# A change to a kernel

A Trainium2 kernel in Tile. Each change is traced through the code before it is run; then its result is given, and at the end why.

## The inputs

From the reference program:

~~~python
kernel_name = 'mk_adj_resnorm_d2_adj_512_b98d68'
def setup_inputs(seed: int = 0):
    np.random.seed(seed)
    _w = jnp.asarray
    def _rec_inputs():
        import jax
        import jax.numpy as jnp
        _gk = jax.random.key(seed)
        x = -0.0002928 + 1 * jax.random.normal(jax.random.fold_in(_gk, 1), (32, 512, 512), jnp.float32)
        _a = jax.random.bernoulli(jax.random.fold_in(_gk, 2), 0.0625, (512, 512))
        _a = jnp.logical_or(_a, jnp.swapaxes(_a, -1, -2))
        _a = jnp.logical_or(_a, jnp.eye(512, dtype=bool))
        _af = _a.astype(jnp.float32)
        adj = _af
        return x, adj
    x, adj = _rec_inputs()
    def _L0_gnn_setup():
        import jax, jax.numpy as jnp
        import numpy as np
        B, N, D = (4, 2048, 512)
        H, HD = (8, 64)
        key = jax.random.key(seed)
        ks = jax.random.split(key, 6)
        x = jax.random.normal(ks[0], (B, N, D), dtype=jnp.float32)
        adj = (jax.random.uniform(ks[1], (N, N)) < 0.1).astype(jnp.float32)
        adj = jnp.maximum(adj, jnp.eye(N, dtype=jnp.float32))
        s = 0.02
        Wq = jax.random.normal(ks[2], (D, H * HD), dtype=jnp.float32) * s
        Wk = jax.random.normal(ks[3], (D, H * HD), dtype=jnp.float32) * s
        Wv = jax.random.normal(ks[4], (D, H * HD), dtype=jnp.float32) * s
        bq = jnp.zeros((H * HD,), dtype=jnp.float32)
        bk = jnp.zeros((H * HD,), dtype=jnp.float32)
        bv = jnp.zeros((H * HD,), dtype=jnp.float32)
        return {'x': x, 'adj': adj, 'Wq': Wq, 'bq': bq, 'Wk': Wk, 'bk': bk, 'Wv': Wv, 'bv': bv}
    _L0_gnn_all = _L0_gnn_setup()
    _L0_gnn_in = {k: v for k, v in _L0_gnn_all.items() if k in ('Wq', 'bq', 'Wk', 'bk', 'Wv', 'bv', )}
    del _L0_gnn_all
    def _L1_gnn_setup():
        import jax, jax.numpy as jnp
        import numpy as np
        B, N, D, O = (8, 4096, 512, 512)
        key = jax.random.key(seed)
        k1, k2, k3, k4 = jax.random.split(key, 4)
        x = jax.random.normal(k1, (B, N, D), dtype=jnp.float32)
        adj = jax.random.uniform(k2, (N, N), dtype=jnp.float32)
        weight = jax.random.normal(k3, (D, O), dtype=jnp.float32) * 0.02
        bias = jax.random.normal(k4, (O,), dtype=jnp.float32) * 0.02
        return {'x': x, 'adj': adj, 'weight': weight, 'bias': bias}
    _L1_gnn_all = _L1_gnn_setup()
    _L1_gnn_in = {k: v for k, v in _L1_gnn_all.items() if k in ('weight', 'bias', )}
    del _L1_gnn_all
    return {
        "x": x,
        "adj": adj,
        "L0_gnn_Wq": _L0_gnn_in["Wq"],
        "L0_gnn_bq": _L0_gnn_in["bq"],
        "L0_gnn_Wk": _L0_gnn_in["Wk"],
        "L0_gnn_bk": _L0_gnn_in["bk"],
        "L0_gnn_Wv": _L0_gnn_in["Wv"],
        "L0_gnn_bv": _L0_gnn_in["bv"],
        "L1_gnn_weight": _L1_gnn_in["weight"],
        "L1_gnn_bias": _L1_gnn_in["bias"],
    }
~~~

## The kernel

This version passes the check below. Parts that the changes do not touch are left out, as marked.

~~~python
from contextlib import ExitStack
import concourse.bass as bass
import concourse.tile as tile
from concourse import mybir
from concourse.masks import make_identity
from concourse._compat import with_exitstack
FP = mybir.dt.float32
FR = mybir.dt.float32r
I32 = mybir.dt.int32
U8 = mybir.dt.uint8
AF = mybir.ActivationFunctionType
ALU = mybir.AluOpType
AX = mybir.AxisListType
EPS = 1e-5
# ... lines 15 to 25 stand in the diff
BOUND = 1.0e20
def load_row(nc, pool, v, name):
    t = pool.tile([P, v.shape[0]], FP, name=name)
    nc.sync.dma_start(t, bass.AP(tensor=v.tensor, offset=v.offset, ap=[[0, P], [1, v.shape[0]]]))
    return t
def load_col(nc, pool, v, name):
    t = pool.tile([P, v.shape[0] // P], FP, name=name)
    nc.sync.dma_start(t, v.rearrange("(c p) -> p c", p=P))
    return t
def load_weight(pool, w, name, queue):
    t = pool.tile([P, w.shape[0] // P, w.shape[1]], FP, name=name)
# ... lines 37 to 39 left out
def general_kernel(ctx: ExitStack, tc, x, adj, Wq, bq, Wk, bk, Wv, bv, W1, b1, out):
    nc = tc.nc
    B, N, D = x.shape
    H = Wq.shape[1] // HD
    NB, DB = N // P, D // P
    root = float(HD) ** 0.5
    consts = ctx.enter_context(tc.tile_pool(name="g_consts", bufs=1))
    work = ctx.enter_context(tc.tile_pool(name="g_work", bufs=1))
    psum = ctx.enter_context(tc.tile_pool(name="g_psum", bufs=1, space=bass.MemoryType.PSUM))
    ident = consts.tile([P, P], FP, name="g_ident")
# ... lines 50 to 52 left out
    wq = load_weight(consts, Wq, "g_wq", nc.scalar)
    wk = load_weight(consts, Wk, "g_wk", nc.sync)
    wv = load_weight(consts, Wv, "g_wv", nc.scalar)
    w1 = load_weight(consts, W1, "g_w1", nc.scalar)
    bq_c = load_col(nc, consts, bq, "g_bq")
    bk_c = load_col(nc, consts, bk, "g_bk")
    bv_r = load_row(nc, consts, bv, "g_bv")
    b1_r = load_row(nc, consts, b1, "g_b1")
    adj_s = consts.tile([P, NB, N], FP, name="g_adj")
# ... lines 62 to 64 left out
    def transpose(dst, src):
        for c in range(NB):
            pt = psum.tile([P, NB, P], FP, name="g_pt")
            for m in range(NB):
                nc.tensor.transpose(pt[:, m, :], src[:, c, m * P:(m + 1) * P], ident)
            nc.vector.tensor_copy(dst[:, :, c * P:(c + 1) * P], pt)
    def product(dst, left, right, bias=None, col=None):
# ... lines 72 to 94 left out
    adjT = consts.tile([P, NB, N], FP, name="g_adjT")
    transpose(adjT, adj_s)
    with tc.For_i(0, B, 1) as b:
# ... lines 98 to 104 left out
        product(q, wq, flip, col=bq_c)
        product(k, wk, flip, col=bk_c)
        product(v, flip, wv, bias=bv_r)
# ... lines 108 to 139 left out
        product(z, y, w1)
        nc.vector.tensor_add(rows, rows, z)
        norm(rows)
        nc.sync.dma_start(out[bass.ds(b, 1)].rearrange("o (c p) d -> p (o c) d", p=P), rows)
def gnn_resnorm_kernel(tc, *args):
    nc = tc.nc
    with tc.tile_pool(name="verdict", bufs=1) as keep:
        verdict = keep.tile([1, 1], I32, name="verdict")
        fast_kernel(tc, verdict, *args)
        amiss = nc.values_load(verdict[0:1, 0:1], min_val=0, max_val=1,
# ... lines 150 to 155 stand in the diff
    B, N, D = x.shape
    H = Wq.shape[1] // HD
# ... lines 158 to 164 stand in the diff
    psum = ctx.enter_context(tc.tile_pool(name="psum", bufs=1, space=bass.MemoryType.PSUM))
    passing = ctx.enter_context(tc.tile_pool(name="passing", bufs=2, space=bass.MemoryType.DRAM))
# ... lines 167 to 181 stand in the diff
            place_squares(IN[b, d], x[b], d)
    def place_squares(t, rows, d):
# ... lines 184 to 209 stand in the diff
    nc.gpsimd.memset(ones, 1.0)
    eps = consts.tile([P, 1], FP, name="eps")
    nc.gpsimd.memset(eps, EPS)
    zero = consts.tile([P, 1], FP, name="zero")
    nc.gpsimd.memset(zero, 0.0)
    watched = consts.tile([P, 2, NB, GROUP], FP, name="watched")
    nc.gpsimd.memset(watched, 0.0)
    adjT = consts.tile([P, NB, N], FR, name="adjT")
    inexact = consts.tile([P, NB], FP, name="inexact")
    gap = consts.tile([P, NB, N], U8, name="gap")
    def adjacency(c):
        turned = work.tile([P, N], FP, name="attT")
        nc.vector.transpose(turned, adj_s[:, c, :, :].rearrange("p j f -> p (j f)"))
# ... lines 223 to 319 stand in the diff
            RSTD[b + which] = work.tile([P, 2 * NB], FP, name="rstd", bufs=3)
            SHIFT[b + which] = work.tile([P, 2 * NB], FP, name="shift", bufs=3)
        st = work.tile([P, nc.vector.BN_STATS_DIM], FP, name="bnst")
        nc.vector.bn_stats(st, X[b][:, c, :])
        nc.vector.bn_aggr(STAT[b + which][:, which * NB + c, :], st)
    def square_root(t, slots):
        nc.scalar.activation(RSTD[t][:, slots], STAT[t][:, slots, 1], AF.Sqrt, bias=eps)
    def invert_root(t, slots):
        rstd = RSTD[t][:, slots]
        nc.vector.reciprocal(rstd, rstd)
        nc.vector.scalar_tensor_tensor(SHIFT[t][:, slots], STAT[t][:, slots, 0], -1.0, rstd,
                                       op0=ALU.mult, op1=ALU.mult)
    def normalise(t, slot):
# ... lines 333 to 433 stand in the diff
        later = []
        for hp in range(g * PAIRS, (g + 1) * PAIRS):
            for j in range(NB):
                e = E[b, hp, j] = work.tile([P, 2, N], FP, name="e", bufs=8)
# ... lines 438 to 444 stand in the diff
                                                   op0=ALU.mult, op1=ALU.add)
                nc.scalar.activation(e, e, AF.Exp, scale=1.0 / root)
            added = [(add_exponentials, b, hp, j) for j in range(1, NB)]
            if hp % PAIRS:
                later = added
            else:
                run(added)
        return later
    def add_exponentials(b, hp, j):
        if j == 1:
            ES[b, hp] = work.tile([P, 2, N], FP, name="es", bufs=PAIRS)
        nc.gpsimd.tensor_add(ES[b, hp], ES[b, hp] if j > 1 else E[b, hp, 0], E[b, hp, j])
    def attend(b, hp):
        po = bank(N)
# ... lines 459 to 471 stand in the diff
        at = AT[b, hp] = work.tile([P, N], FP, name="attT")
        if (b, hp // PAIRS) == (B - 1, HP // PAIRS - 1):
            nc.scalar.activation(at, po, AF.Copy)
            return
        nc.vector.transpose(at, po)
        TURNED[b, hp] = passing.tile([P, N], FP, name="turned")
        nc.sync.dma_start(TURNED[b, hp], at)
    def fetch_rows(b, hp):
        rows = ROWS[b, hp] = work.tile([P, NB, P], FP, name="rows")
        turned = TURNED.pop((b, hp)).rearrange("(i r) (c j f) -> j r c i f", r=SQ, c=NB, f=SQ)
        for j in range(P // SQ):
            nc.sync.dma_start(rows[j * SQ:(j + 1) * SQ, :, :].rearrange("p c (i f) -> p c i f", f=SQ), turned[j])
    def fold_squares(b, hp):
# ... lines 485 to 498 stand in the diff
            nc.sync.dma_start(PASSED[b, hp // PAIRS], part.rearrange("p i c h -> p i (c h)"))
    def fetch_parts(b, g):
        part = PART[b, g].rearrange("p a c h -> p a (c h)")
        passed = PASSED.pop((b, g)).rearrange("(a r) i x -> i r a x", r=SQ)
        for i in range(P // SQ):
            nc.sync.dma_start(part[i * SQ:(i + 1) * SQ, :, :], passed[i])
    def add_up(b, g):
        both = work.tile([P, 2, NB, GROUP], FP, name="inverse")
        total, inverse = both[:, 0, :, :], both[:, 1, :, :]
        nc.vector.tensor_reduce(total, PART.pop((b, g)).rearrange("p a c h -> p c h a"), axis=AX.X, op=ALU.add)
        nc.vector.reciprocal(inverse, total)
        nc.gpsimd.tensor_add(watched, watched, both)
        INVERSE[b, g] = inverse
    def inverse_of(b, hp):
        first = 2 * hp % GROUP
# ... lines 514 to 521 left out
        cols = X[b][:, :, hp * P:(hp + 1) * P]
        nc.gpsimd.tensor_add(cols, cols, ROWS.pop((b, hp)))
    def last_residual(b, hp):
        pt = bank(NB, 2, HD)
# ... lines 526 to 528 left out
        cols = X[b][:, :, hp * P:(hp + 1) * P]
        nc.vector.tensor_add(cols, pt.rearrange("p c s d -> p c (s d)"), cols)
    def judge():
        seen = consts.tile([P, 3], FP, name="seen")
        nc.vector.tensor_reduce(seen[:, 0:2], watched.rearrange("p k c h -> p k (c h)"), axis=AX.X, op=ALU.add)
        nc.vector.tensor_reduce(seen[:, 2:3], inexact, axis=AX.X, op=ALU.add)
        well = consts.tile([P, 4], FP, name="well")
        nc.vector.tensor_scalar(well[:, 0:2], seen[:, 0:2], BOUND, None, op0=ALU.is_le)
        nc.vector.tensor_scalar(well[:, 2:3], seen[:, 2:3], 0.0, None, op0=ALU.is_equal)
        nc.vector.tensor_reduce(well[:, 3:4], well[:, 0:3], axis=AX.X, op=ALU.min)
        return well[:, 3:4]
    def run(units):
        for unit in units:
            unit[0](*unit[1:])
    still = work.tile([P, N], FP, name="attT")[:, 0:P]
    nc.vector.memset(still, 0.0)
# ... lines 545 to 597 stand in the diff
        lo, hi = which * NB, (which + 1) * NB
        return [(square_root, t, slice(lo, hi)), (invert_root, t, slice(lo, hi))] + [
# ... lines 600 to 607 stand in the diff
        merged = []
# ... lines 609 to 756 stand in the diff
    import numpy as np
    import concourse.bacc as bacc
    from concourse.bass_utils import run_bass_kernel_spmd
    nc = bacc.Bacc("TRN2", target_bir_lowering=False, num_devices=1)
    arrays, args = {}, []
    for name in _INS:
        a = np.ascontiguousarray(inputs[name])
        arrays[f"in_{name}_dram"] = a
        args.append(nc.dram_tensor(f"in_{name}_dram", a.shape, mybir.dt.from_np(a.dtype), kind="ExternalInput").ap())
    shape = arrays["in_x_dram"].shape
# ... lines 767 to 771 left out
~~~

## The check

Each version is built for the chip and then run in the instruction-level simulator with its race detector on. The run must end, and the outputs must be finite and agree with the reference within bounds. A version can fail by a data race, a semaphore race, a deadlock, NaN or inf, wrong values, a read of memory that it has not written, or a refusal by the build. The simulator fills memory that was never written with NaN and refuses most reads of bytes that still belong to an earlier tile. Tile gives a tile its slot at its first write; tiles of one tag take their slots in the order in which the code first writes them, while other ready work may be reordered; a deadlock over slots is found when the kernel is built.

## Change 1, to the kernel above

~~~diff
--- before.py
+++ after.py
@@ -15,11 +15,8 @@
 NEG = -1.0e9
 P = 128
 HD = 64
-FACTORS = {1: ("A11", "B11"), 2: ("A12", "B21"), 3: ("S4", "B22"), 4: ("A22", "T4"),
-           5: ("S1", "T1"), 6: ("S2", "T2"), 7: ("S3", "T3")}
-ORDER = (1, 5, 6, 7, 2, 3, 4)
-A_AT = {"A11": 0, "A12": 1, "A21": 2, "S3": 2, "A22": 3, "S1": 4, "S2": 5, "S4": 6}
-B_AT = {"B11": 0, "B21": 1, "B12": 2, "T3": 2, "B22": 3, "T1": 4, "T2": 5, "T4": 6}
+EPSILON = 2.0 ** -12
+SHRINK = 1.0 - 2.0 ** -13
 SQ = 32
 XIN = 4
 GROUP = 4
@@ -150,6 +147,7 @@
                                skip_runtime_bounds_check_because="it is a comparison's result, 0 or 1")
         with tc.If(amiss > 0):
             general_kernel(tc, *args)
+HIGH, REST, BOTH = 0, 1, 2
 @with_exitstack
 def fast_kernel(ctx: ExitStack, tc, verdict, x, adj, Wq, bq, Wk, bk, Wv, bv, W1, b1, out):
     nc = tc.nc
@@ -158,7 +156,7 @@
     HP = H // 2
     NB = N // P
     DB = D // P
-    assert N == 512 and D == 512 and H * HD == D and B > 2
+    assert N == 512 and D == 512 and H * HD == D and B > 3
     root = float(HD) ** 0.5
     consts = ctx.enter_context(tc.tile_pool(name="consts", bufs=1))
     work = ctx.enter_context(tc.tile_pool(name="work", bufs=2))
@@ -167,15 +165,19 @@
     ctx.enter_context(tc.manual_schedule())
     def bank(*shape):
         return psum.tile([P, *shape], FP, name="bank", tag="bank", bufs=8)
+    def plain(t):
+        return t.bitcast(FP)
     X, IN = {}, {}
-    half = N // 2
+    def rows_tile(b):
+        if b == B - 1:
+            return work.tile([P, NB, D], FP, name="xlast", tag="wv", bufs=1)
+        return work.tile([P, NB, D], FP, name="xs", bufs=2)
     def load(b):
-        X[b] = work.tile([P, NB, D], FP, name="xT" if b == B - 1 > 1 else "xs", bufs=1 if b == B - 1 > 1 else 2)
+        X[b] = rows_tile(b)
         nc.sync.dma_start(X[b], x[b].rearrange("(c p) d -> p c d", p=P))
-    def load_block(b, c, cols=slice(0, D)):
-        if (b, c) not in IN:
-            IN[b, c] = work.tile([P, D], FP, name="xin", bufs=XIN)
-        nc.sync.dma_start(IN[b, c][:, cols], x[b, c * P:(c + 1) * P, cols])
+    def load_block(b, c):
+        IN[b, c] = work.tile([P, D], FP, name="xin", bufs=XIN)
+        nc.sync.dma_start(IN[b, c], x[b, c * P:(c + 1) * P, :])
     def load_squares(b):
         for d in range(DB):
             IN[b, d] = work.tile([P, N // SQ, SQ], FP, name="xin", bufs=XIN)
@@ -184,26 +186,26 @@
         for i in range(P // SQ):
             cols = rows[:, d * P + i * SQ:d * P + (i + 1) * SQ]
             nc.sync.dma_start(t[i * SQ:(i + 1) * SQ, :, :], cols.rearrange("(j r) f -> r j f", r=SQ))
-    def load_factors(w, name, t=None):
-        if t is None:
-            t = consts.tile([P, 7, 2, half], FP, name=name)
-        for s in range(2):
-            nc.sync.dma_start(t[:, 2 * s:2 * s + 2, :, :].rearrange("p a c f -> p (a c) f"),
-                              w[:, s * half:(s + 1) * half].rearrange("(c p) f -> p c f", p=P))
-        return t
-    wq = consts.tile([P, 7, 2, half], FP, name="wq")
-    def load_factor(name, r, c):
-        nc.sync.dma_start(wq[:, B_AT[name], :, :], Wq[r * half:(r + 1) * half, c * half:(c + 1) * half].rearrange(
-            "(c p) f -> p c f", p=P))
-    for c in range(2):
-        load_block(0, c, slice(0, half))
-    load_factor("B11", 0, 0)
-    for c in range(2):
-        load_block(0, c, slice(half, D))
-    for c in (2, 3):
+    RAW = {}
+    def load_raw(which, w, m):
+        if m % 2 == 0:
+            RAW[which, m // 2] = work.tile([P, 2, DB, P], FP, name="e", bufs=8)
+        nc.sync.dma_start(RAW[which, m // 2][:, m % 2, :, :],
+                          w[:, m * P:(m + 1) * P].rearrange("(c p) f -> p c f", p=P))
+    def load_halves(which, w, name, bufs):
+        for i in range(2):
+            RAW[which, i] = work.tile([P, 2, D], FP, name=name, bufs=bufs)
+            nc.sync.dma_start(RAW[which, i], w[2 * i * P:2 * (i + 1) * P, :].rearrange("(c p) f -> p c f", p=P))
+    load_block(0, 0)
+    load_raw("q", Wq, 0)
+    for c in range(1, NB):
         load_block(0, c)
-    for name, r, c in (("B21", 1, 0), ("B12", 0, 1), ("B22", 1, 1)):
-        load_factor(name, r, c)
+    load_raw("k", Wk, 0)
+    bq_c = load_col(nc, consts, bq, "bq_c")
+    bk_c = load_col(nc, consts, bk, "bk_c")
+    for m in range(1, DB):
+        load_raw("q", Wq, m)
+        load_raw("k", Wk, m)
     ident = consts.tile([P, P], FP, name="ident")
     make_identity(nc, ident)
     ones = consts.tile([P, 1], FP, name="ones")
@@ -223,97 +225,102 @@
         nc.scalar.activation(adjT[:, c, :], turned, AF.Copy)
         nc.vector.tensor_scalar(gap[:, c, :], turned, 0.0, None, op0=ALU.is_equal)
     def look_for_low_half(c):
-        kept = work.tile([P, N], FR, name="high")
+        kept = work.tile([P, N], FR, name="kept", tag="turn")
         squares = adj_s[:, c, :, :].rearrange("p j f -> p (j f)")
         nc.scalar.activation(kept, squares, AF.Copy)
         cut = work.tile([P, N], FP, name="attT")
-        nc.vector.tensor_tensor(cut, squares, kept.bitcast(FP), op=ALU.not_equal)
+        nc.vector.tensor_tensor(cut, squares, plain(kept), op=ALU.not_equal)
         nc.vector.tensor_reduce(inexact[:, c:c + 1], cut, axis=AX.X, op=ALU.add)
     XT, QT, KT, V = {}, {}, {}, {}
-    def sum_weights(w, n):
-        b11, b21, b12, b22, t1, t2, t4 = (w[:, i, :, :] for i in range(7))
-        nc.vector.tensor_sub(*((t1, b12, b11), (b12, b22, b12), (t2, b22, t1), (t4, b21, t2))[n])
-    def combine(w, bias, which=range(4)):
-        for n in which:
-            sum_weights(w, n)
-        width = bias.shape[1] // 2
-        nc.vector.tensor_sub(bias[:, width:], bias[:, width:], bias[:, :width])
-    def combine_rows(t, engine=nc.gpsimd, which=range(3)):
-        a11, a12, a21, _, s1, s2, s4 = (t[:, i, :, :] for i in range(7))
-        for n in which:
-            engine.tensor_sub(*((s2, s1, a11), (a21, a11, a21), (s4, a12, s2))[n])
-    def x_transpose(b, c, sides=(0, 1)):
-        if b not in XT:
-            XT[b] = work.tile([P, 7, 2, half], FP, name="xT", bufs=1)
-        xt = XT[b]
-        pt = bank(2, 2, P)
-        for d in (2 * s + k for s in sides for k in range(2)):
-            nc.tensor.transpose(pt[:, d // 2, d % 2, :], IN[b, c][:, d * P:(d + 1) * P], ident)
-        below, cols, lo, hi = c // 2, slice(c % 2 * P, (c % 2 + 1) * P), sides[0], sides[-1] + 1
-        nc.scalar.activation(xt[:, 2 * below + lo:2 * below + hi, :, cols], pt[:, lo:hi, :, :], AF.Copy)
-        if below:
-            nc.vector.tensor_add(xt[:, A_AT["S1"], :, cols], pt[:, 1, :, :], xt[:, A_AT["A21"], :, cols])
+    def split_high(high, a):
+        nc.scalar.activation(high, a, AF.Copy, scale=EPSILON * SHRINK)
+    def split_rest(rest, high, a):
+        nc.vector.scalar_tensor_tensor(rest, plain(high), -1.0 / EPSILON, a, op0=ALU.mult, op1=ALU.add)
+    def split_both(both, high, rest, engine=nc.gpsimd):
+        engine.tensor_sub(both, plain(high), plain(rest))
+    def split_weight(high, rest, both, w, temp):
+        nc.scalar.activation(high, w, AF.Copy, scale=SHRINK / EPSILON)
+        nc.scalar.activation(temp, w, AF.Copy, scale=SHRINK)
+        nc.vector.scalar_tensor_tensor(rest, w, 1.0 / EPSILON, plain(high), op0=ALU.mult, op1=ALU.subtract)
+        nc.gpsimd.tensor_sub(both, plain(rest), plain(temp))
+    def factors(name="factors"):
+        return work.tile([P, 3, DB, N], FR, name=name, tag="factors", bufs=1)
+    def x_transpose(c):
+        if c == 0:
+            XT[0] = factors()
+        pt = bank(DB, P)
+        for d in range(DB):
+            nc.tensor.transpose(pt[:, d, :], IN[0, c][:, d * P:(d + 1) * P], ident)
+        high, rest, both = (XT[0][:, f, :, c * P:(c + 1) * P] for f in range(3))
+        split_high(high, pt)
+        split_rest(rest, high, pt)
+        split_both(both, high, rest)
+    TURN = {}
     def turn_squares(b, d):
+        TURN[b, d] = work.tile([P, N], FP, name="turn", bufs=2)
+        nc.vector.transpose(TURN[b, d], IN[b, d].rearrange("p j f -> p (j f)"))
+    def split_x(b, d):
         if d == 0:
-            XT[b] = work.tile([P, 7, 2, half], FP, name="xT", bufs=1)
-        xt = XT[b]
-        nc.vector.transpose(xt[:, d // 2:d // 2 + 3:2, d % 2, :],
-                            IN[b, d].rearrange("p j f -> p (j f)").rearrange("p (a n) -> p a n", a=2))
-    def sum_rows(b):
-        xt = XT[b]
-        nc.gpsimd.tensor_add(xt[:, A_AT["S1"], :, :], xt[:, A_AT["A21"], :, :], xt[:, A_AT["A22"], :, :])
-        combine_rows(xt)
-    def block_product(pm, t, w, i, turned=False, parts=(0, 1)):
-        left, right = FACTORS[i]
-        left, right = t[:, A_AT[left], :, :], w[:, B_AT[right], :, :]
-        if turned:
-            left, right = right, left
-        for r in parts:
-            for d in range(2):
-                nc.tensor.matmul(pm[:, r, :], left[:, d, r * P:(r + 1) * P], right[:, d, :],
-                                 start=(d == 0), stop=(d == 1))
-    def project(b, which, i, pm=None):
-        w, bias, store = {"q": (wq, bq_c, QT), "k": (wk, bk_c, KT), "v": (wv, bv_r, V)}[which]
-        values = which == "v"
-        if i == 1:
-            store[b] = [work.tile([P, NB, half] if values else [P, 2, N], FP, name=which, bufs=3 if values else 2) for _ in range(2)]
-        if values:
-            c11, c12 = (t[:, 0:2, :] for t in store[b])
-            c21, c22 = (t[:, 2:4, :] for t in store[b])
-        else:
-            c11, c12 = (t[:, :, 0:half] for t in store[b])
-            c21, c22 = (t[:, :, half:] for t in store[b])
-        if pm is None:
-            pm = bank(2, half)
-            block_product(pm, XT[b], w, i, turned=not values)
-        add = nc.vector.tensor_add
-        if i in (1, 5):
-            out_, s = (c11, 0) if i == 1 else (c22, 1)
-            if values:
-                add(out_, pm, bias[:, None, s * half:(s + 1) * half].to_broadcast([P, 2, half]))
-            else:
-                for r in range(2):
-                    nc.scalar.activation(out_[:, r, :], pm[:, r, :], AF.Identity,
-                                         bias=bias[:, 2 * s + r:2 * s + r + 1])
-        elif i == 6:
-            add(c12, pm, c11)
-        elif i == 7:
-            add(c21, pm, c12)
-            nc.gpsimd.tensor_add(c12, c12, c22)
-            nc.gpsimd.tensor_add(c22, c22, c21)
-        else:
-            into = {2: c11, 3: c12, 4: c21}[i]
-            add(into, pm, into)
+            XT[b] = factors()
+        high, rest, both = (XT[b][:, f, d, :] for f in range(3))
+        a = TURN.pop((b, d))
+        split_high(high, a)
+        split_rest(rest, high, a)
+        split_both(both, high, rest)
     def flips(b):
-        return [(turn_squares, b, d) for d in range(DB)] + [(sum_rows, b)] if b < B else []
-    def projections(b):
         if b >= B:
             return []
-        units = [(project, b, which, i) for which in "qkv" for i in ORDER]
-        for n in (5, 12):
-            units[n:n + 4] = units[n + 2:n + 4] + units[n:n + 2]
-        return units
-    STAT, RSTD, SHIFT, HIGH, LOW = {}, {}, {}, {}, {}
+        return [(turn_squares, b, 0), (turn_squares, b, 1), (split_x, b, 0), (turn_squares, b, 2), (split_x, b, 1),
+                (turn_squares, b, 3), (split_x, b, 2), (split_x, b, 3)]
+    SEQUENCE = [(which, m) for m in range(DB) for which in "qk"]
+    CHUNK, KEPT = {}, {}
+    AHEAD = 3
+    def chunks():
+        return [work.tile([P, DB, P], FR, name="stream", bufs=3 * AHEAD) for _ in range(3)]
+    def make_chunk(which, m):
+        CHUNK[0, which, m] = made = chunks()
+        w = RAW[which, m // 2][:, m % 2, :, :]
+        split_weight(*made, w, work.tile([P, DB, P], FR, name="temp", tag="turn"))
+        for f, part in enumerate(made):
+            KEPT[which, m, f] = passing.tile([P, DB, P], FP, name=f"kept_{which}{m}{f}", bufs=1)
+            nc.sync.dma_start(KEPT[which, m, f], plain(part))
+    def fetch_chunk(n):
+        b, (which, m) = n // len(SEQUENCE), SEQUENCE[n % len(SEQUENCE)]
+        if b >= B:
+            return
+        CHUNK[b, which, m] = chunks()
+        for f, part in enumerate(CHUNK[b, which, m]):
+            nc.sync.dma_start(plain(part), KEPT[which, m, f])
+    def three_passes(near, far, left, right):
+        for f, pm in ((HIGH, near), (REST, near), (BOTH, far)):
+            for d in range(DB):
+                nc.tensor.matmul(pm, left(f, d), right(f, d), start=(f != REST and d == 0),
+                                 stop=(f != HIGH and d == DB - 1))
+    def project(b, which, m):
+        bias, store = {"q": (bq_c, QT), "k": (bk_c, KT)}[which]
+        n = b * len(SEQUENCE) + SEQUENCE.index((which, m))
+        if b == 0 and n + AHEAD < len(SEQUENCE):
+            make_chunk(*SEQUENCE[n + AHEAD])
+        near, far = bank(N), bank(N)
+        w, xt = CHUNK.pop((b, which, m)), XT[b]
+        three_passes(near, far, lambda f, d: w[f][:, d, :], lambda f, d: xt[:, f, d, :])
+        if n + AHEAD >= len(SEQUENCE):
+            fetch_chunk(n + AHEAD)
+        t = store[b, m] = work.tile([P, N], FP, name=which, bufs=DB)
+        nc.scalar.activation(t, near, AF.Identity, bias=bias[:, m:m + 1], scale=1.0 + EPSILON)
+        nc.vector.tensor_add(t, far, t)
+    def project_values(b, r):
+        near, far = bank(N), bank(N)
+        xt = XT[b]
+        three_passes(near, far, lambda f, d: xt[:, f, d, r * P:(r + 1) * P], lambda f, d: wv[:, f, d, :])
+        t = V[b, r] = work.tile([P, N], FP, name="v", bufs=NB)
+        nc.vector.scalar_tensor_tensor(t, near, 1.0 + EPSILON, bv_r, op0=ALU.mult, op1=ALU.add)
+        nc.vector.tensor_add(t, far, t)
+    def projections(b):
+        return [(project, b, which, m) for which, m in SEQUENCE] if b < B else []
+    def values(b):
+        return [(project_values, b, r) for r in range(NB)] if b < B else []
+    STAT, RSTD, SHIFT, HIGHS, LOWS = {}, {}, {}, {}, {}
     def statistics(b, which, c):
         if b + which not in STAT:
             STAT[b + which] = work.tile([P, 2 * NB, 2], FP, name="stat", bufs=3)
@@ -333,101 +340,74 @@
         row = X[t - slot // NB][:, slot % NB, :]
         nc.scalar.activation(row, row, AF.Identity, bias=SHIFT[t][:, slot:slot + 1],
                              scale=RSTD[t][:, slot:slot + 1])
-    def split_high(b, d):
-        if b == B - 2 and d > 1:
-            both = work.tile([P, 2, NB, P], FR, name="k", bufs=2)
-            high, low = both[:, 0, :, :], both[:, 1, :, :]
+    def split(b, d):
+        cols = X[b][:, :, d * P:(d + 1) * P]
+        if b == B - 2:
+            high = work.tile([P, NB, P], FR, name="high", tag="q", bufs=DB)
+            low = work.tile([P, NB, P], FR, name="low", tag="k", bufs=DB)
         else:
-            high = work.tile([P, NB, P], FR, name="high")
-            low = work.tile([P, NB, P], FR, name="low")
-        HIGH[b, d], LOW[b, d] = high, low
-        nc.gpsimd.dma_start(high, X[b][:, :, d * P:(d + 1) * P])
-    def split_low(b, d):
-        cols = X[b][:, :, d * P:(d + 1) * P]
-        nc.vector.tensor_sub(LOW[b, d], cols, HIGH[b, d].bitcast(FP))
-        if b != B - 2:
+            halves = work.tile([P, 2, NB, P], FR, name="halves", tag="e", bufs=8)
+            high, low = halves[:, 0, :, :], halves[:, 1, :, :]
+        HIGHS[b, d], LOWS[b, d] = high, low
+        nc.scalar.activation(high, cols, AF.Copy)
+        if b == B - 2:
+            nc.vector.tensor_sub(low, cols, plain(high))
+        else:
+            nc.gpsimd.tensor_sub(low, cols, plain(high))
             nc.gpsimd.tensor_add(cols, cols, b1_r[:, None, d * P:(d + 1) * P].to_broadcast([P, NB, P]))
-    def split(b, d):
-        split_high(b, d)
-        split_low(b, d)
     def store(b, blocks=None):
         for c in blocks or ():
             nc.sync.dma_start(out[b, c * P:(c + 1) * P, :], X[b][:, c, :])
         if blocks is None:
             nc.sync.dma_start(out[b].rearrange("(c p) d -> p c d", p=P), X[b])
     def turn_over(b):
-        store(b - 2)
+        if b > 1:
+            store(b - 2)
         load(b)
-    YT, MIX = {}, {}
+    YT = {}
+    def split_y(b, d, pm):
+        high, rest, both = (YT[b][:, f, d, :] for f in range(3))
+        split_high(high, pm)
+        split_rest(rest, high, pm)
+        split_both(both, high, rest)
     def aggregate(b, d):
         if d == 0:
-            YT[b] = work.tile([P, 7, 2, half], FP, name="yT", bufs=1)
-        yt = YT[b]
-        pm = bank(2, half)
-        parts = [part[:, m, :] for part in (LOW.pop((b, d)), HIGH.pop((b, d))) for m in range(NB)]
+            YT[b] = factors()
+        pm = bank(N)
+        parts = [part[:, m, :] for part in (LOWS.pop((b, d)), HIGHS.pop((b, d))) for m in range(NB)]
         for n, part in enumerate(parts):
-            nc.tensor.matmul(pm.rearrange("p a n -> p (a n)"), part, adjT[:, n % NB, :],
-                             start=(n == 0), stop=(n == 2 * NB - 1))
-        nc.scalar.activation(yt[:, d // 2:d // 2 + 3:2, d % 2, :], pm, AF.Copy)
-        if d >= 2:
-            nc.vector.tensor_add(yt[:, A_AT["S1"], d % 2, :], pm[:, 1, :], yt[:, A_AT["A21"], d % 2, :])
-        if d == DB - 1:
-            combine_rows(yt)
+            nc.tensor.matmul(pm, part, adjT[:, n % NB, :], start=(n == 0), stop=(n == 2 * NB - 1))
+        split_y(b, d, pm)
     def split_rows(b, c):
-        if c > 1:
-            both = work.tile([P, 2, D], FR, name="k", bufs=2)
-            high, low = both[:, 0, :], both[:, 1, :]
-        else:
-            high = work.tile([P, D], FR, name="high")
-            low = work.tile([P, D], FR, name="low")
-        HIGH[b, c], LOW[b, c] = high, low
+        halves = work.tile([P, 2, D], FR, name="halves", tag="e", bufs=8)
+        high, low = halves[:, 0, :], halves[:, 1, :]
+        HIGHS[b, c], LOWS[b, c] = high, low
         row = X[b][:, c, :]
         nc.scalar.activation(high, row, AF.Copy)
-        nc.vector.tensor_sub(low, row, high.bitcast(FP))
+        nc.vector.tensor_sub(low, row, plain(high))
     def add_bias(b, c):
         nc.gpsimd.tensor_add(X[b][:, c, :], X[b][:, c, :], b1_r)
     def aggregate_rows(b):
-        yt = YT[b] = work.tile([P, 7, 2, half], FP, name="yT", bufs=1)
-        banks = [bank(2, half) for _ in range(DB)]
+        banks = [bank(N) for _ in range(DB)]
         for c in range(NB):
             for d, pm in enumerate(banks):
-                for part in (LOW[b, c], HIGH[b, c]):
-                    nc.tensor.matmul(pm.rearrange("p a n -> p (a n)"), part[:, d * P:(d + 1) * P], adjT[:, c, :],
-                                     start=(c == 0 and part is LOW[b, c]), stop=(c == NB - 1 and part is HIGH[b, c]))
+                for part in (LOWS[b, c], HIGHS[b, c]):
+                    nc.tensor.matmul(pm, part[:, d * P:(d + 1) * P], adjT[:, c, :],
+                                     start=(c == 0 and part is LOWS[b, c]), stop=(c == NB - 1 and part is HIGHS[b, c]))
+        YT[b] = factors()
         for d, pm in enumerate(banks):
-            block = yt[:, d // 2:d // 2 + 3:2, d % 2, :]
-            if d == 1:
-                nc.vector.tensor_copy(block, pm)
-            else:
-                nc.scalar.activation(block, pm, AF.Copy)
-            if d >= 2:
-                nc.vector.tensor_add(yt[:, A_AT["S1"], d % 2, :], pm[:, 1, :], yt[:, A_AT["A21"], d % 2, :])
-        combine_rows(yt)
-    def convolve(b, i):
-        pm = bank(2, half)
-        block_product(pm, YT[b], w1, i)
-        x11, x12, x21, x22 = (X[b][:, 2 * r:2 * r + 2, s * half:(s + 1) * half] for r in range(2) for s in range(2))
-        if i == 1:
-            MIX[b] = work.tile([P, 2, half], FP, name="mix", tag="q" if b >= B - 3 else "low", bufs=2)
-            nc.scalar.activation(MIX[b], pm, AF.Copy)
-        if i in (6, 7):
-            mixed = MIX[b]
-            if b == B - 1:
-                MIX[b] = work.tile([P, 2, half], FP, name="mix", tag="q", bufs=2)
-            nc.vector.tensor_add(MIX[b], pm, mixed)
-            for block in (x12,) if i == 6 else (x21, x22) if b == B - 1 else (x22,):
-                nc.gpsimd.tensor_add(block, block, MIX[b])
-        for block in {1: (x11,), 5: (x12, x22), 2: (x11,), 3: (x12,), 4: (x21,)}.get(i, ()):
-            if i > 1 or b < B - 1:
-                nc.vector.tensor_add(block, pm, block)
-        if i == 2 and b == B - 1:
-            nc.gpsimd.tensor_add(x11, x11, MIX[b])
-        if i == 4 and b < B - 1:
-            nc.gpsimd.tensor_add(x21, x21, MIX[b])
+            split_y(b, d, pm)
+    def convolve(b, r):
+        near, far = bank(N), bank(N)
+        yt = YT[b]
+        three_passes(near, far, lambda f, d: yt[:, f, d, r * P:(r + 1) * P], lambda f, d: w1[:, f, d, :])
+        row = X[b][:, r, :]
+        nc.vector.scalar_tensor_tensor(row, near, 1.0 + EPSILON, row, op0=ALU.mult, op1=ALU.add)
+        nc.vector.tensor_add(row, far, row)
     def aggregation(b):
         return [[(f, b, d) for d in range(DB)] if b >= 0 else [] for f in (split, aggregate)]
     def convolution(b):
-        return [(convolve, b, i) for i in (1, 2, 5, 6, 7, 3, 4)] if b >= 0 else []
+        return [(convolve, b, r) for r in range(NB)] if b >= 0 else []
     E, ES, OUT, AT, ROWS, SQUARES, PART, INVERSE, TURNED, PASSED = ({} for _ in range(10))
     PAIRS = GROUP // 2
     def scores(b, g):
@@ -438,7 +418,7 @@
                 ps = [bank(N) for _ in range(2)]
                 for s in range(2):
                     lanes = slice(s * HD, (s + 1) * HD)
-                    keys, queries = KT[b][hp // 2][lanes, hp % 2, :], QT[b][hp // 2][lanes, hp % 2, :]
+                    keys, queries = KT[b, hp][lanes, :], QT[b, hp][lanes, :]
                     nc.tensor.matmul(ps[s], keys[:, j * P:(j + 1) * P], queries, start=True, stop=True)
                 for s in range(2):
                     nc.vector.scalar_tensor_tensor(e[:, s, :], gap[:, j, :], NEG * root, ps[s],
@@ -459,13 +439,11 @@
         for j in range(NB):
             e = E.pop((b, hp, j))
             for s in range(2):
-                h = 2 * (hp % 2) + s
-                values = V[b][hp // 2][:, j, h * HD:(h + 1) * HD]
-                nc.tensor.matmul(po[s * HD:(s + 1) * HD, :], values, e[:, s, :],
+                h = 2 * hp + s
+                nc.tensor.matmul(po[s * HD:(s + 1) * HD, :], V[b, j][:, h * HD:(h + 1) * HD], e[:, s, :],
                                  start=(j == 0), stop=(j == NB - 1))
-        if (b, hp // PAIRS) != (B - 1, HP // PAIRS - 1):
-            late = (b, hp) == (0, 1)
-            SQUARES[b, hp] = work.tile([P, 2, N], FP, name="v" if late else "e", bufs=3 if late else 8)
+        if (b, hp // PAIRS) != (B - 1, HP // PAIRS - 1) and (b, hp) != (0, 1):
+            SQUARES[b, hp] = work.tile([P, 2, N], FP, name="e", bufs=8)
         OUT[b, hp] = po
     def turn_out(b, hp):
         po = OUT.pop((b, hp))
@@ -485,14 +463,18 @@
         if hp % PAIRS == 0:
             PART[b, hp // PAIRS] = work.tile([P, P // SQ, NB, GROUP], FP, name="part", bufs=1)
         part = PART[b, hp // PAIRS]
-        if (b, hp // PAIRS) == (B - 1, HP // PAIRS - 1):
-            square = work.tile([P, 2, N], FP, name="v", bufs=3)
+        es = ES.pop((b, hp))
+        if (b, hp // PAIRS) == (B - 1, HP // PAIRS - 1) or (b, hp) == (0, 1):
+            squares = [work.tile([P, N], FP, name="square", tag="turn") for _ in range(2)]
+            for s in range(2):
+                nc.vector.transpose(squares[s], es[:, s, :])
         else:
             square = SQUARES.pop((b, hp))
-        nc.vector.transpose(square.rearrange("p s n -> p (s n)"), ES.pop((b, hp)).rearrange("p s n -> p (s n)"))
+            nc.vector.transpose(square.rearrange("p s n -> p (s n)"), es.rearrange("p s n -> p (s n)"))
+            squares = [square[:, s, :] for s in range(2)]
         for s in range(2):
             nc.vector.tensor_reduce(part[:, :, :, 2 * (hp % PAIRS) + s].rearrange("p i c -> p c i"),
-                                    square[:, s, :].rearrange("p (c i f) -> p c i f", c=NB, f=SQ), axis=AX.X,
+                                    squares[s].rearrange("p (c i f) -> p c i f", c=NB, f=SQ), axis=AX.X,
                                     op=ALU.add)
         if hp % PAIRS == PAIRS - 1:
             PASSED[b, hp // PAIRS] = passing.tile([P, P // SQ, NB * GROUP], FP, name="passed")
@@ -545,53 +527,40 @@
     pm = bank(P)
     for _ in range(7):
         nc.tensor.matmul(pm, still, still, start=True, stop=True)
+    for c in range(NB):
+        x_transpose(c)
+        if c < AHEAD:
+            make_chunk(*SEQUENCE[c])
     first = projections(0)
-    for c in range(2):
-        x_transpose(0, c, (0,))
-    one, two = bank(2, half), bank(2, half)
-    block_product(one, XT[0], wq, 1, turned=True, parts=(0,))
-    for c in range(2):
-        x_transpose(0, c, (1,))
-    block_product(one, XT[0], wq, 1, turned=True, parts=(1,))
-    x_transpose(0, 2)
-    wk = consts.tile([P, 7, 2, half], FP, name="wk")
-    nc.scalar.activation(wk[:, 0, 0, 0:1], zero, AF.Copy)
-    bq_c = load_col(nc, consts, bq, "bq_c")
-    load_factors(Wk, "wk", wk)
-    bk_c = load_col(nc, consts, bk, "bk_c")
-    wv = load_factors(Wv, "wv")
+    load_halves("v", Wv, "e", 8)
     bv_r = load_row(nc, consts, bv, "bv_r")
-    adj_s = work.tile([P, NB, N // SQ, SQ], FP, name="yT", bufs=1)
+    adj_s = work.tile([P, NB, N // SQ, SQ], FP, name="xs", bufs=2)
     for c in range(NB):
         place_squares(adj_s[:, c, :, :], adj, c)
-    if B > 1:
-        load_squares(1)
-    load(0)
-    w1 = load_factors(W1, "w1")
+    wv = work.tile([P, 3, DB, N], FR, name="wv", bufs=1)
+    w1 = consts.tile([P, 3, DB, N], FR, name="w1")
+    w1_raw = work.tile([P, DB, D], FP, name="xs", bufs=2)
+    nc.sync.dma_start(w1_raw, W1.rearrange("(c p) f -> p c f", p=P))
     b1_r = load_row(nc, consts, b1, "b1_r")
-    if B > 1:
-        load(1)
-    x_transpose(0, 3)
-    block_product(two, XT[0], wq, 2, turned=True)
-    for n in (0, 2, 1):
-        sum_weights(wq, n)
-        combine_rows(XT[0], nc.vector, ({0: 0, 2: 1, 1: 2}[n],))
-    project(0, "q", 1, one)
-    combine(wq, bq_c, (3,))
-    run(first[1:3])
-    sum_weights(wk, 0)
-    run(first[3:4])
-    project(0, "q", 2, two)
-    combine(wk, bk_c, (1, 2, 3))
-    run(first[5:9])
-    combine(wv, bv_r)
-    run(first[9:10])
+    load_squares(1)
+    def split_matrix(t, w, i, temp):
+        split_weight(*(t[:, f, 2 * i:2 * i + 2, :] for f in range(3)), w, temp)
+    def split_values_weight(i):
+        split_matrix(wv, RAW["v", i], i, work.tile([P, 2, N], FR, name="temp2", tag="es", bufs=PAIRS))
+    def split_last_weight(i):
+        split_matrix(w1, w1_raw[:, 2 * i:2 * i + 2, :], i, work.tile([P, 2, N], FR, name="temp2", tag="es", bufs=PAIRS))
+    run(first[:4])
     for c in range(NB):
         adjacency(c)
-        run(first[10 + c:11 + c])
-    run(first[14:16])
     later = scores(0, 0)
-    run(first[16:18] + later + first[18:])
+    run(later)
+    run(first[4:])
+    for i in range(2):
+        split_values_weight(i)
+    run(values(0))
+    run(flips(1))
+    for i in range(2):
+        split_last_weight(i)
     def norm(t, which):
         if t - which < 0:
             return []
@@ -600,8 +569,8 @@
             (normalise, t, slot) for slot in range(lo, hi)]
     def folds(b, g):
         return [(fold_squares, b, hp) for hp in range(g * PAIRS, (g + 1) * PAIRS)]
-    def survey(b):
-        return [(statistics, b, 1, c) for c in range(NB)] if b >= 0 else []
+    def survey(b, which=1):
+        return [(statistics, b, which, c) for c in range(NB)] if b >= 0 else []
     def residuals(b, g):
         return [[(f, b, hp) for hp in range(g * PAIRS, (g + 1) * PAIRS)] for f in (scale_rows, add_rows)]
     def merge(units, behind):
@@ -609,148 +578,109 @@
         for k in range(max(len(units), len(behind))):
             merged += units[k:k + 1] + (behind[k] if k < len(behind) else [])
         return merged
-    def units_of(b):
-        made, turned = projections(b + 1), flips(b + 2)
-        splits, gathered = aggregation(b - 1)
+    def first_slot(b):
         old, seen = norm(b - 1, 1), survey(b - 2)
-        fresh, young = ([(statistics, b - 1, 0, c) for c in range(NB)], norm(b - 1, 0)) if b else ([], [])
+        fresh, young = survey(b - 1, 0), norm(b - 1, 0)
         scaled, added = residuals(b, 0)
         if b == B - 1:
-            first, second = folds(b, 1)
-            fetched = [(fetch_parts, b, 1)]
-            behind = [fresh[:2], fresh[2:], young[:1] + scaled[:1], young[1:3] + [first], young[3:5] + [second],
-                      young[5:] + fetched + splits[:1], splits[1:] + scaled[1:]]
-            return [merge(convolution(b - 2), behind),
-                    added + gathered[:2] + seen + gathered[2:3] + old[:2] + gathered[3:]]
-        ready = [(turn_over, b)] if b > 1 else []
-        if old:
-            behind = [seen[:2], seen[2:], old[:2], old[2:4] + fresh[:2], old[4:] + ready + fresh[2:]] + [
-                [u] for u in young]
-        elif b:
-            behind = [ready + fresh] + [[u] for u in young]
-            behind += [[(look_for_low_half, c)] for c in range(NB)]
+            behind = [fresh + scaled[:1], young + scaled[1:] + added + folds(b, 1)[:1],
+                      folds(b, 1)[1:] + [(fetch_parts, b, 1)]]
+            return [(add_up, b, 0)] + merge(convolution(b - 2), behind)
+        ready = [(turn_over, b)]
+        if b == 0:
+            behind = [[(look_for_low_half, c) for c in range(2)], [(look_for_low_half, c) for c in range(2, 4)],
+                      ready, [], [], []]
         else:
-            behind = [[]] + [[(sum_weights, w1, n)] for n in range(4)]
-        behind += [[] for _ in range(11 - len(behind))]
-        behind += [splits[:1], scaled + added, splits[1:2]]
-        slot0 = merge(made[:16], behind)
-        values = made[16:]
+            behind = [seen[:2], seen[2:] + old[:2], old[2:] + fresh[:2], ready + fresh[2:], young[:2], young[2:]]
+        behind += [scaled + added]
+        return [(add_up, b, 0)] + merge(projections(b + 1), behind)
+    def second_slot(b):
+        splits, gathered = aggregation(b - 1)
         scaled, added = residuals(b, 1)
-        slot1 = values[:3] + gathered[:1] + splits[2:3] + gathered[1:2] + splits[3:] + scaled[:1]
-        slot1 += values[3:]
-        if b == B - 2 > 0:
-            slot1 += [(load, B - 1)]
-        slot1 += gathered[2:3] + turned[:1] + gathered[3:]
+        if b == B - 1:
+            return splits + gathered
+        units = merge(values(b + 1), [splits[:1], splits[1:2], splits[2:3], splits[3:]])
+        units += [(add_up, b, 1)] + gathered[:2] + scaled[:1] + gathered[2:] + [(take_scores, b + 1, 0)]
+        if b == B - 2:
+            units += [(load, B - 1)]
         convolved = convolution(b - 1) if b < B - 2 else []
-        slot1 += merge(convolved, [scaled[1:] + added[:1] + turned[1:2], turned[2:3], turned[3:4], [], [], [],
-                                   added[1:] + turned[4:]])
-        return [slot0, slot1]
-    GROUPS = H // GROUP
-    groups = [(b, g) for b in range(B) for g in range(GROUPS)]
-    for i, (b, g) in enumerate(groups):
-        for hp in range(g * PAIRS, (g + 1) * PAIRS):
-            attend(b, hp)
-            if i < len(groups) - 1 and (i or hp == 0):
-                fold_squares(b, hp)
-            if hp % PAIRS == PAIRS - 1 and i < len(groups) - 1:
-                fetch_rows(b, hp - 1)
-                if i:
+        units += merge(convolved, [scaled[1:] + added[:1], added[1:]])
+        return units + flips(b + 2)
+    def take_scores(b, g):
+        run(scores(b, g))
+    for b in range(B):
+        for g in range(H // GROUP):
+            last = (b, g) == (B - 1, H // GROUP - 1)
+            late = b == g == 0
+            for hp in range(g * PAIRS, (g + 1) * PAIRS):
+                attend(b, hp)
+                if not last and not (late and hp == 1):
+                    fold_squares(b, hp)
+                if hp % PAIRS == PAIRS - 1 and not last:
+                    fetch_rows(b, hp - 1)
+                    if not late:
+                        fetch_parts(b, g)
+                turn_out(b, hp)
+                if hp % PAIRS == PAIRS - 1 and not last:
+                    fetch_rows(b, hp)
+            if g == 0:
+                later = scores(b, 1)
+                if late:
+                    fold_squares(b, 1)
                     fetch_parts(b, g)
-            turn_out(b, hp)
-            if i == hp == 0:
-                run(flips(1))
-            if hp % PAIRS == PAIRS - 1 and i < len(groups) - 1:
-                fetch_rows(b, hp)
-        if g == 0:
-            slots = units_of(b)
-        if i < len(groups) - 1:
-            later = scores(*groups[i + 1])
-            if i == 0:
-                fold_squares(b, 1)
-                fetch_parts(b, g)
-            slots[g].insert(3 if i else 8, (add_up, b, g))
-        if g == 0 and b + 2 < B:
-            load_squares(b + 2)
-        for unit in slots[g]:
-            run([unit])
-            if unit[0] == convolve or unit[0] == project and unit[3] == 7:
+                if b + 2 < B:
+                    load_squares(b + 2)
+                units = first_slot(b)
+                run(units[:2])
                 run(later)
-                later = []
-        run(later)
-        later = []
-    add_up(B - 1, GROUPS - 1)
+                run(units[2:])
+            else:
+                run(second_slot(b))
+    add_up(B - 1, H // GROUP - 1)
     t = B - 1
-    rest, last = convolution(t - 1), convolution(t)
+    rest, final = convolution(t - 1), convolution(t)
     for hp in range(HP - PAIRS, HP):
         last_residual(t, hp)
     for c in range(NB):
         statistics(t, 0, c)
     for c in range(NB):
         add_bias(t - 1, c)
-    run(rest[:1])
-    run(norm(t - 1, 1)[2:])
-    if t > 1:
-        store(t - 2)
-    ahead = norm(t, 0)
-    run(ahead[:1] + rest[1:2] + ahead[1:2])
-    seen = survey(t - 1)
+    ahead, behind = norm(t, 0), survey(t - 2) + norm(t - 1, 1)
+    run(rest[:1] + ahead[:2] + rest[1:2])
     for c in range(NB):
         run(ahead[2 + c:3 + c])
         split_rows(t, c)
-        if c == 0:
-            add_bias(t, c)
-        if c == 2:
-            well = judge()
-        run(rest[2 + c:3 + c])
-        if c > 0:
-            add_bias(t, c)
-    run(rest[2 + NB:])
+        add_bias(t, c)
+        if c < 2:
+            run(rest[2 + c:3 + c])
+    run(behind)
+    store(t - 2)
     aggregate_rows(t)
-    halves = {}
-    spare = work.tile([P, NB, 2, nc.vector.BN_STATS_DIM], FP, name="part", bufs=1)
-    def half_statistics(c, s):
-        if c not in halves:
-            halves[c] = spare[:, c, :, :]
-        nc.vector.bn_stats(halves[c][:, s, :], X[t][:, c, s * half:(s + 1) * half])
-    def close(c):
-        nc.vector.bn_aggr(STAT[t + 1][:, NB + c, :], halves[c])
+    well = judge()
+    run(survey(t - 1))
+    next_ = norm(t, 1)
     for table, name, shape in ((STAT, "stat", (2 * NB, 2)), (RSTD, "rstd", (2 * NB,)), (SHIFT, "shift", (2 * NB,))):
         table[t + 1] = work.tile([P, *shape], FP, name=name, bufs=3)
-    next_ = norm(t, 1)
-    run(seen[:2])
-    beside = {1: seen[2:3], 2: seen[3:] + next_[:1], 5: next_[1:4], 6: next_[4:]}
-    upper, lower = slice(NB, NB + 2), slice(NB + 2, 2 * NB)
-    for unit in last:
-        run([unit] + beside.get(unit[2], []))
-        if unit[2] == 7:
-            for c in range(2):
-                half_statistics(c, 0)
-        if unit[2] == 6:
+    for r, unit in enumerate(final):
+        run([unit])
+        statistics(t, 1, r)
+        slot = slice(NB + r, NB + r + 1)
+        square_root(t + 1, slot)
+        invert_root(t + 1, slot)
+        if r == NB - 1:
+            row = X[t][:, r, :]
+            nc.vector.tensor_scalar(row, row, STAT[t + 1][:, NB + r, 0:1], RSTD[t + 1][:, NB + r:NB + r + 1],
+                                    op0=ALU.subtract, op1=ALU.mult)
+        else:
+            normalise(t + 1, NB + r)
+        store(t, [r])
+        if r == 0:
+            run(next_)
             store(t - 1)
-        if unit[2] == 3:
-            for c in range(2):
-                half_statistics(c, 1)
-                close(c)
-            square_root(t + 1, upper)
-        if unit[2] == 7:
+        if r == 1:
             pm = bank(N)
             nc.tensor.matmul(pm[0:1, 0:1], well, ones[:, 0:1], start=True, stop=True)
             nc.vector.tensor_scalar(verdict, pm[0:1, 0:1], P - 0.5, None, op0=ALU.is_lt)
-    invert_root(t + 1, upper)
-    for c in range(2):
-        normalise(t + 1, NB + c)
-        store(t, [c])
-    for c in (2, 3):
-        half_statistics(c, 1)
-        half_statistics(c, 0)
-        close(c)
-    square_root(t + 1, lower)
-    invert_root(t + 1, lower)
-    normalise(t + 1, NB + 2)
-    row = X[t][:, 3, :]
-    nc.vector.tensor_scalar(row, row, STAT[t + 1][:, NB + 3, 0:1], RSTD[t + 1][:, NB + 3:NB + 4],
-                            op0=ALU.subtract, op1=ALU.mult)
-    store(t, [3, 2])
 _INS = ["x", "adj", "L0_gnn_Wq", "L0_gnn_bq", "L0_gnn_Wk", "L0_gnn_bk", "L0_gnn_Wv", "L0_gnn_bv",
         "L1_gnn_weight", "L1_gnn_bias"]
 def kernel(**inputs):
~~~

### Trace

1. Hunks in order.
- Constants: the factor tables go; `EPSILON`, `SHRINK`, `HIGH, REST, BOTH` come in.
- Loads: `xlast` on tag "wv" (bufs 1), raw Wq/Wk in tag "e" (bufs 8), `load_halves`.
- `kept` moves to tag "turn".
- Projections: three-way split into float32r, tags "factors" (bufs 1), "turn" (2), "stream" (9), DRAM `KEPT`, "q"/"k"/"v" (4 each), two banks `near`, `far`.
- `split`, `aggregate`, `convolve`: halves in "e" (or "q"/"k" at B-2), YT in "factors".
- `scores`, `attend`, `fold_squares`: new indices, squares in "turn" for (0,1).
- Prologue: `adj_s` and `w1_raw` in tag "xs", `wv` in work, `w1` in consts.
- Schedule: `first_slot`, `second_slot`, new tail.

2. Arithmetic. With ε = 2^-12 and s = `SHRINK`: high = r(εsa), rest = a − high/ε, both = high − rest. For weights: high_w = r(sw/ε), rest_w = w/ε − high_w, both_w = rest_w − r(sw). Write high = εH, rest = R, high_w = Wh/ε, rest_w = Wr/ε, temp = Wh. Then near = H·Wh + R·Wr/ε, and far = (εH − R)(Wr/ε − Wh) = H·Wr − εH·Wh − R·Wr/ε + R·Wh. So (1+ε)·near + far = (H+R)(Wh+Wr) = a·w. R·Wr/ε is about 2^-14·a·w, so its rounding is small. The identity holds.

3. PSUM flags. `start=(f != REST and d == 0)` opens `near` at HIGH d=0, continues through REST, and opens `far` at BOTH d=0. Each is [P,512] fp32, a whole bank of its own, so no group clears another's bits.

4. Operand legality. `split_rest` has at most one PSUM input (`a`, when called from `x_transpose` or `split_y`); its other input is in SBUF. `split_both` on GpSimd touches only SBUF. `fetch_chunk` writes `plain(part)` from an FP DRAM tile on the sync queue, so it is not a cast. Does the builder accept a float32r matmul operand written through an fp32 view by DMA? The Trainium skill does not say; this remains a build risk.

5. SBUF, KiB per partition.
- consts: w1 24, adjT 8, gap 2, bv_r 2, b1_r 2, ident 0.5, small tiles about 0.5, total 39.
- work: xs 16, xin 8 (XIN 4), e 32, attT 4, turn 4, factors 24, stream 18, q/k/v 24, wv 24, es 8 (PAIRS 2), rows 4, total 166.
- Small work tiles in bytes: part 256, inverse 256, stat 192, rstd and shift 192, bnst about 64, so about 1 KiB.
- Sum about 206 KiB, roughly 210,900 bytes, against about 208 KiB (212,992) by the Trainium skill, "SBUF — State Buffer". It fits narrowly, unless left-out lines allocate more.

6. Prologue slots.
- "e": RAW q0,k0,q1,k1 take 4 slots and the Wv halves 2. q0 and k0 free after chunks 2 and 3; q1 after chunk 6 (made in `first[3]`). k1 lives until `first[4]`, the Wv halves until `split_values_weight`.
- `scores(0, 0)` wants 8 tiles with only 5 free, and E is released by `attend`, which needs V, which comes after `first[4:]` and `values(0)`.
- Is this a cycle? Tiles 1 to 5 get slots. Tile 6 needs k1 or a Wv half to be released. k1's last reader is the DVE `scalar_tensor_tensor` in `make_chunk("k", 3)`, written later in the code than the DVE write of e tile 6.
- The kernel runs under `tc.manual_schedule()`. If DVE keeps code order, tile 6's write blocks DVE, and the readers of k1 and both Wv halves stand behind it on DVE and ACT.

7. Check of the count in step 6.
- `load_raw` makes one tile per pair of m: ("q",0) at m=0, ("k",0), then ("q",1) and ("k",1) at m=2. That is 4 tiles. `load_halves("v", Wv, "e", 8)` adds 2.
- SEQUENCE is q0,k0,q1,k1,q2,k2,q3,k3. The prologue makes n=0..2, and `first[:4]` (n=0..3) makes n=3..6. So ("q",0) ends at n=2, ("k",0) at n=3, ("q",1) at n=6, and ("k",1) only at n=7.
- Before `scores(0, 0)` three tiles are live: ("k",1), ("v",0), ("v",1). Five slots are free.
- `scores(0,0)` runs hp=0,1 × j=0..3, which is 8 tiles of `bufs=8`. All eight stay live until `attend(0, hp)` in the main loop.
- `add_exponentials` reads them but does not release them. The `attend` matmuls need `V[0, j]`, which needs `wv`, which needs `split_values_weight`.

8. Can reordering break the cycle? Suppose that ready work may be reordered in spite of `tc.manual_schedule()`.
- `make_chunk("k",3)` needs three "stream" slots. With 9 slots, chunks 4,5,6 are live after `first[3]`, and chunk 7 is made before project 4's matmuls.
- In `project`, `make_chunk(n+3)` comes before `three_passes` of n. At n=0, chunks 0,1,2 hold all 9 slots and chunk 3 needs a slot. Its ACT write waits for chunk 0's matmuls on PE, which do not depend on it. The evacuation follows on ACT afterwards, so this resolves.
- If DVE may run chunk 7's and the Wv splits' work ahead of the stalled e write, the three slots free without `attend`. The "es" tag then matters.
- `ES[0,0]` and `ES[0,1]` are first written by `add_exponentials` before the `temp2` tiles of tag "es" (bufs 2). Tiles of one tag are first written in code order, so `temp2` for i=0 needs ES[0,0] or ES[0,1] released.
- ES[0,0] is released by `fold_squares(0, 0)`, which reads ES and writes `SQUARES[0,0]`, an "e" tile that comes after all eight score tiles and needs a freed slot.
- ES[0,1] is read by `fold_squares(0, 1)` into "turn" tiles. Those come in tag order after `flips(1)`'s TURN tiles, whose `split_x` writes XT[1] into the single "factors" slot. That slot is held by XT[0] until `values(0)` has read it.

9. Closing the loop.
- `split_values_weight(0)` writes `temp` (`temp2`), which waits for an "es" slot.
- ES[0,0] waits on SQUARES[0,0]. This needs tiles 6, 7 and 8 placed first, yet only k1 can free. The Wv halves could free only after the `activation(temp, w, ...)` that reads them, which is the blocked write. The E tiles free only after `attend`, which needs V and hence `wv` `both`, hence `temp`.
- ES[0,1] is complete only after tiles 5 to 8 exist, and tiles 7 and 8 have no slot. It is still given its slot at j=1 (tile 6), ahead of `temp2` in tag order.
- Both "es" slots are held, and every release depends on `temp2`. The cycle holds under any reordering.

10. Remaining places. In "xs", `adj_s` is freed by `look_for_low_half` before `turn_over(0)`, and `w1_raw` by `split_last_weight`. At b ≥ 1, `store(b-2)` precedes `load(b)`. `xlast` follows the last `values`. None of these is reached before the cycle.

11. Weighing. The slot cycle between "e" and "es" in the prologue is certain on every schedule and would be found when the kernel is built. Space fits narrowly and the float32r view is only a possible refusal, so both rank below it. The forecast is a deadlock.

Verdict before the run: it deadlocks (chance of passing: 4 in 100).

### Result

The version deadlocked.

~~~text
DeadlockException: Deadlock detected!
Tile e_430 (needed by I-435, InstTensorScalarPtr from kernel.py::424) is waiting for a slot of tag 'e' (without tag= or offset=, a tile's tag is its name) of pool 'work' (bufs=8); all of that tag's slots are held by e_197, e_199, e_386, e_394, e_402, e_410, e_422, e_92.
Tile bank_489 (needed by I-491, InstMatmult from kernel.py::297) is waiting for a slot of tag 'bank' (without tag= or offset=, a tile's tag is its name) of pool 'psum' (bufs=8); all of that tag's slots are held by bank_431, bank_432, bank_439, bank_440, bank_447, bank_448, bank_472, bank_473.
If the tiles on a line above must be live at the same time, raise bufs= for their tag or give some of them another tag.
  line 698, in kernel: with tile.TileContext(nc) as tc:
~~~

## Trying a fix

Steps 6 and 9 found this: `e_92`, `e_197`, `e_199` are the raw `k` pair and the Wv halves, so `e_430`, the sixth score tile, has no slot; `bank_489` is stuck behind. The raw weights and `temp2` tiles must finish before the scores claim "e" and "es".

~~~diff
--- before.py
+++ after.py
@@ -553,13 +553,13 @@
     for c in range(NB):
         adjacency(c)
-    later = scores(0, 0)
-    run(later)
     run(first[4:])
     for i in range(2):
         split_values_weight(i)
+    for i in range(2):
+        split_last_weight(i)
+    later = scores(0, 0)
+    run(later)
     run(values(0))
     run(flips(1))
-    for i in range(2):
-        split_last_weight(i)
     def norm(t, which):
         if t - which < 0:
~~~

With every weight split first, all six raw "e" tiles and the four `temp2` tiles are released without `attend`, so eight score tiles and two `ES` tiles fit. Moving `split_last_weight` too keeps its `temp2` from waiting on `fold_squares`. Live tiles do not grow. The deadlock may have hidden a narrow SBUF total, a refusal of float32r operands written through `plain`, or a later slot cycle; passing is somewhat likelier than not. Chance of passing: 66 in 100.

The patched version passed the check.

The run confirms that the eight score tiles find slots once the splits come first; the patched version was not run on a chip. It cures the fault by changing code order only. It gives up the early start of `scores(0, 0)`, which now stands behind four more projections and the splits of Wv and W1. Moving `split_last_weight` was not tested alone. A tag of their own for the Wv halves and `temp2` would not be enough: the raw `k` pair would still leave seven slots in "e" for eight score tiles, and by step 5 only about 2 KiB is left for halves that take 8 KiB.

## Why change 1 failed

The rule is from the code and the message: tiles that are live together must fit `bufs`. At `scores(0, 0)` three staging tiles in "e" still have reads that are written after the scores, and eight more tiles are wanted, 11 against `bufs=8`, while the score tiles free only in `attend`, which needs V. The earlier kernel kept no weights in "e", so its `scores(0, 0)` found all eight slots free.

On a chip. The build stops while the instructions are being ordered, so no program exists and nothing reaches a chip.

The trace in hindsight. Step 7 decided it: three raw tiles live, five slots free, eight wanted; the message shows the sixth tile stalled, as step 6 said. Step 9's "is still given its slot at j=1 (tile 6)" holds only under the reordering of step 8: in this run tile 6 got no slot, so ES[0,1] was not yet written, and the message names no wait on "es"; `temp2` still follows it in tag order. With `e_92`, likely RAW("k", 1), still held, that reordering likely did not occur. The patched version leaves `fetch_chunk` and the pool sizes as they were, so the doubts of steps 4 and 5 are settled for build and simulator. Step 10 is false at b = 1: `turn_over` calls `store(b - 2)` only `if b > 1`.

To carry over. When staging tiles borrow the tag of a later stage, count the borrowed tiles that still have reads to come at the point where that stage claims its `bufs`, and check whether their last readers are written after it or depend on it.
